# A change to a kernel

A Trainium2 kernel in Tile. Each change is traced through the code before it is run; then its result is given, and at the end why.

## The inputs

From the reference program:

~~~python
kernel_name = 'mk_adj_preln_d4_adj_256_35f1ef'
~~~

The reference program's inputs, by name, type and shape:

~~~text
x: float32 [128, 64, 256]
adj: int32 [128, 64, 64]
nodemask: float32 [128, 64]
L0_gnn_W: float32 [256, 256]
L0_gnn_a_src: float32 [4, 64]
L0_gnn_a_dst: float32 [4, 64]
L1_gnn_W: float32 [256, 256]
L1_gnn_a: float32 [512, 1]
L2_gnn_W_fwd: float32 [256, 256]
L2_gnn_W_bwd: float32 [256, 256]
L2_gnn_W_loop: float32 [256, 256]
L2_gnn_Wg_fwd: float32 [256, 256]
L2_gnn_Wg_bwd: float32 [256, 256]
L2_gnn_Wg_loop: float32 [256, 256]
L2_gnn_b_fwd: float32 [39, 256]
L2_gnn_b_bwd: float32 [39, 256]
L2_gnn_b_loop: float32 [1, 256]
L2_gnn_bg_fwd: float32 [39, 256]
L2_gnn_bg_bwd: float32 [39, 256]
L2_gnn_bg_loop: float32 [1, 256]
L3_gnn_weight: float32 [3, 256, 256]
L3_gnn_w_ih: float32 [768, 256]
L3_gnn_w_hh: float32 [768, 256]
L3_gnn_b_ih: float32 [768]
L3_gnn_b_hh: float32 [768]
~~~

## The kernel

This version passes the check below. Parts that the changes do not touch are left out, as marked.

~~~python
from contextlib import ExitStack
import concourse.bass as bass
import concourse.tile as tile
from concourse import mybir
from concourse._compat import with_exitstack
from concourse.masks import make_identity
F32 = mybir.dt.float32
I32 = mybir.dt.int32
AF = mybir.ActivationFunctionType
ALU = mybir.AluOpType
AX = mybir.AxisListType
PSUM = bass.MemoryType.PSUM
P = 128
N = 64
D = 256
K = D // P
G = 4
T = G * P
H, F = 4, 64
NEG0 = -1000000000.0
NEG1 = -9000000000000000.0
ALPHA = 0.2
EPS = 1e-5
BIG, TINY = 3.0e38, 1.0e-24
BOUND = 6.25
NREL = 39
RC = 5
LAYERS = 3
def rows(ap, p=P):
    return ap.rearrange("(k p) f -> p k f", p=p)
def over_partitions(ap, n):
    return bass.AP(tensor=ap.tensor, offset=ap.offset, ap=[[0, P], [1, n]])
def side_by_side(jobs):
    jobs = [[0.0, total, job] for job, total in jobs]
    while jobs:
        job = min(jobs, key=lambda j: j[0] / j[1])
        done = next(job[2], None)
        if done is None:
            jobs.remove(job)
        else:
            job[0] += done
def alone(job):
    while True:
        try:
            next(job)
        except StopIteration as end:
            return end.value
@with_exitstack
def kernel_body(
    ctx: ExitStack,
    tc: tile.TileContext,
    x: bass.AP,
# ... lines 53 to 57 left out
    a1: bass.AP,
    W_fwd: bass.AP,
    W_bwd: bass.AP,
    W_loop: bass.AP,
# ... lines 62 to 76 left out
):
    nc = tc.nc
    B = x.shape[0]
    NP = B * N // P
    NG = NP // G
    xr = x.rearrange("b n d -> (b n) d").rearrange("(t q) d -> q t d", q=P)
    ar = adj.rearrange("b n m -> (b n) m").rearrange("(t q) m -> q t m", q=P)
    tr = adj.rearrange("(u a g) i j -> a i u g j", a=2, g=2)
    outr = out.rearrange("b n d -> (b n) d").rearrange("(t q) d -> q t d", q=P)
    const = ctx.enter_context(tc.tile_pool(name="const", bufs=1))
    w0e = const.tile([P, K, D + 2 * H], F32, name="w0e")
    w1e = const.tile([P, K, D + 2], F32, name="w1e")
    ident = const.tile([P, P], F32, name="ident")
    mhalf = const.tile([P, G], F32, name="mhalf")
    same = const.tile([P, P], F32, name="same")
    diag = const.tile([P, N], F32, name="diag")
    amax = const.tile([P, NG], F32, name="amax")
    flag = const.tile([1, 1], I32, name="flag")
    wc = const.tile([P, LAYERS, K, 3 * D], F32, name="wc")
    whh = const.tile([P, K, 3 * D], F32, name="whh")
    bi = const.tile([P, 6], F32, name="bi")
    bh = const.tile([P, 6], F32, name="bh")
    brz = const.tile([P, 4], F32, name="brz")
    def layernorm_T(work, psum, src, hT, natural=None):
        st = work.tile([P, G, 6], F32, name="st")
        mv = work.tile([P, G, 2], F32, name="mv")
# ... lines 103 to 105 left out
        var = work.tile([P, G], F32, name="var")
        rstd = work.tile([P, G], F32, name="rstd")
# ... lines 108 to 110 left out
        hn = work.tile([P, G, D], F32, name="hn")
        for p in range(G):
            nc.vector.tensor_scalar(
                hn[:, p, :], src[:, p, :], mv[:, p, 0:1], rstd[:, p : p + 1],
                op0=ALU.subtract, op1=ALU.mult,
            )
        yield 0.3
        for k in range(K):
            pt = psum.tile([P, T], F32, name="tp")
            for p in range(G):
                nc.tensor.transpose(pt[:, p * P : (p + 1) * P], hn[:, p, k * P : (k + 1) * P], ident)
            nc.scalar.activation(hT[:, k, :], pt, AF.Relu)
        if natural is not None:
            nc.vector.tensor_scalar(natural, hn, 0.0, None, op0=ALU.max)
        yield 0.9
    def transpose_blocks(psum, dst, src, rblocks, scale=1.0):
        for k in range(K):
            for r0 in range(0, rblocks, 4):
                n = min(4, rblocks - r0)
                pt = psum.tile([P, T], F32, name="tp")
                for r in range(n):
                    nc.tensor.transpose(pt[:, r * P : (r + 1) * P], src[:, r0 + r, k * P : (k + 1) * P], ident)
                o = dst[:, k, r0 * P : (r0 + n) * P]
                if scale == 1.0:
                    nc.vector.tensor_copy(o, pt[:, : n * P])
                else:
                    nc.vector.tensor_scalar(o, pt[:, : n * P], scale, None, op0=ALU.mult)
    def relational_weights(work, psum, w, W, Wg, scale=1.0):
        wn = work.tile([P, K, D], F32, name="wn")
        gn = work.tile([P, K, D], F32, name="gn")
        nc.scalar.dma_start(wn, rows(W))
        nc.scalar.dma_start(gn, rows(Wg))
        gT = work.tile([P, K, D], F32, name="gT")
        transpose_blocks(psum, gT, gn, K)
        transpose_blocks(psum, w[:, :, :D], wn, K, scale)
        for f in range(K):
            pm = psum.tile([P, 512], F32, name="mm")
            for k in range(K):
                nc.tensor.matmul(
                    pm[:, :D], wn[:, k, f * P : (f + 1) * P], gT[:, k, :], start=(k == 0), stop=(k == K - 1)
                )
            nc.vector.tensor_copy(w[:, f, D:], pm[:, :D])
    def elu_add(work, src, o):
        em = work.tile([P, G, D], F32, name="em")
        nc.vector.tensor_scalar(em, o, 0.0, None, op0=ALU.min)
        nc.scalar.activation(em, em, AF.Exp)
        nc.vector.scalar_tensor_tensor(em, em, -1.0, o, op0=ALU.add, op1=ALU.max)
        nc.gpsimd.tensor_tensor(src, src, em, ALU.add)
    def block_diagonal(dst, src, scalar, op):
        for half in range(2):
            b = slice(half * N, (half + 1) * N)
            nc.vector.tensor_scalar(dst[b, :, b], src[b], scalar, None, op0=op)
    def values(work, psum, src, heads, we):
        fo = D // heads
        hT = work.tile([P, K, T], F32, name="hT")
        yield from layernorm_T(work, psum, src, hT)
        wh = work.tile([P, G, D + heads], F32, name="wh")
        wv = wh.rearrange("p g (h f) -> p g h f", h=heads)
        nc.gpsimd.memset(wv[:, :, :, fo:], 1.0)
        es = work.tile([P, G, 2 * heads], F32, name="es")
        for p in range(G):
            pm = psum.tile([P, 512], F32, name="mm")
            for k in range(K):
                nc.tensor.matmul(
                    pm[:, : D + 2 * heads], hT[:, k, p * P : (p + 1) * P], we[:, k, :],
                    start=(k == 0), stop=(k == K - 1),
                )
            nc.scalar.copy(wv[:, p, :, :fo], pm[:, :D].rearrange("p (h f) -> p h f", h=heads))
            nc.vector.tensor_copy(es[:, p, :], pm[:, D : D + 2 * heads])
            yield 0.9
        return wv, es
    def aggregate(work, psum, lhsT, wv, heads):
        fo = D // heads
        o = work.tile([P, G, heads, fo], F32, name="o")
        for p in range(G):
            po = psum.tile([P, 512], F32, name="mm")
            pv = po[:, : D + heads].rearrange("p (h f) -> p h f", h=heads)
            for h in range(heads):
                nc.tensor.matmul(pv[:, h, :], lhsT(p, h), wv[:, p, h, :], start=True, stop=True)
            rec = work.tile([P, heads], F32, name="rec")
            nc.vector.reciprocal(rec, pv[:, :, fo])
            nc.vector.tensor_tensor(
                o[:, p], pv[:, :, :fo], rec[:, :, None].to_broadcast([P, heads, fo]), ALU.mult
            )
            yield 0.9 if heads > 1 else 0.45
        return o.rearrange("p g h f -> p g (h f)")
    def along(psum, hnat, abd, aT, c):
        pa = psum.tile([P, T], F32, name="tp")
        for p in range(G):
            nc.tensor.matmul(
                pa[:, p * P : (p + 1) * P], hnat[:, p, c * P : (c + 1) * P], abd[:, p, :],
                start=True, stop=True,
            )
        nc.vector.tensor_copy(aT[:, c, :], pa)
        return 0.9
    def before_recurrence(work, psum, src, adjacency, abd):
        hT = work.tile([P, K, T], F32, name="hT")
        hnat = work.tile([P, G, D], F32, name="hnat")
        yield from layernorm_T(work, psum, src, hT, natural=hnat)
        block_diagonal(abd, adjacency, 0.0, ALU.not_equal)
        aT = work.tile([P, K, T], F32, name="aT")
        for c in range(K):
            yield along(psum, hnat, abd, aT, c)
        return hT, aT
    def recurrence(work, psum, start, src, abd, store):
        hT, aT = start
        class Gate:
            def __init__(self, name, chunk, n):
                self.pg = psum.tile([P, T], F32, name=name)
                self.chunk, self.n, self.done = chunk, n, 0
            def add(self, w, m, k):
                nc.tensor.matmul(
                    self.pg, w[:, k, self.chunk * P : (self.chunk + 1) * P], m[:, k, :],
                    start=(self.done == 0), stop=(self.done == self.n - 1),
                )
                self.done += 1
                return 0.86
        def back(hT, hnat, c, plus=None):
            pt = psum.tile([P, G, P], F32, name="tp")
            for p in range(G):
                nc.tensor.transpose(pt[:, p, :], hT[:, c, p * P : (p + 1) * P], ident)
            if plus is None:
                nc.vector.tensor_copy(hnat[:, :, c * P : (c + 1) * P], pt)
            else:
                nc.vector.tensor_tensor(hnat[:, :, c * P : (c + 1) * P], pt, plus[:, :, c * P : (c + 1) * P], ALU.add)
            return 0.45
        def update(c, pr, ph, pi, pz, hT, hnew):
            r = work.tile([P, T], F32, name="r")
            nc.scalar.activation(r, pr, AF.Tanh, bias=brz[:, c : c + 1], scale=0.5)
            t = work.tile([P, T], F32, name="t")
# ... lines 241 to 243 left out
            nt = work.tile([P, T], F32, name="nt")
            nc.scalar.activation(nt, t, AF.Tanh, bias=bi[:, 4 + c : 5 + c])
            d = work.tile([P, T], F32, name="d")
            nc.gpsimd.tensor_tensor(d, hT[:, c, :], nt, ALU.subtract)
            yield
            z = work.tile([P, T], F32, name="z")
# ... lines 250 to 253 left out
        for i in range(LAYERS):
            last = i == LAYERS - 1
            w = wc[:, i]
            hnew = work.tile([P, K, T], F32, name="hT")
# ... lines 258 to 282 left out
            hnat = work.tile([P, G, D], F32, name="hnat")
            yield back(hnew, hnat, 0, src if last else None)
            n = Gate("nn", 5, 2)
            yield n.add(w, aT, 0) + n.add(w, aT, 1)
            z = Gate("rz", 3, 4)
            second = update(1, r.pg, h.pg, n.pg, z.pg, hT, hnew)
            next(second)
            yield z.add(whh, hT, 0) + z.add(whh, hT, 1)
            if not last:
                new = work.tile([P, K, T], F32, name="aT")
                yield along(psum, hnat, abd, new, 0)
            yield z.add(w, aT, 0) + z.add(w, aT, 1)
            next(second)
            hT = hnew
            if not last:
                aT = new
        yield back(hT, hnat, 1, src)
        store(hnat)
    with ExitStack() as s1:
        once = s1.enter_context(tc.tile_pool(name="once", bufs=1))
        work = s1.enter_context(tc.tile_pool(name="work", bufs=2))
        psum = s1.enter_context(tc.tile_pool(name="psum", bufs=2, space=PSUM))
        class Layer:
            shared = {"hn": 2, "o": 2, "em": 1, "st": 4, "mv": 4, "var": 4, "rstd": 4, "rec": 4}
            def __init__(self, layer, pool, bufs):
                self.layer, self.pool, self.bufs = layer, pool, bufs
            def tile(self, shape, dtype, name):
                if name in self.shared:
                    return work.tile(shape, dtype, name=name, tag=name, bufs=self.shared[name])
                return self.pool.tile(shape, dtype, name=f"{name}{self.layer}", bufs=self.bufs.get(name, 1))
        W = [Layer(0, work, {"wh": 2, "es": 2, "fd": 2, "gd": 2}), Layer(1, work, {}), Layer(2, work, {"sg": 2})]
        nc.scalar.dma_start(w0e[:, :, :D], rows(W0))
        AT, XG, AG = [], [], []
        def load_group(g):
            at = work.tile([P, G // 2, 2, N], I32, name="at", bufs=3)
            for a in range(2):
                for u in range(G // 2):
                    nc.sync.dma_start(at[a * N : (a + 1) * N, u], tr[a][:, g * G // 2 + u])
            xg = work.tile([P, G, D], F32, name="xg", bufs=5)
            nc.sync.dma_start(xg, xr[:, g * G : (g + 1) * G, :])
            AT.append(at)
            XG.append(xg)
        def load_edges(g):
            ag = work.tile([P, G, N], I32, name="ag", bufs=3)
            nc.sync.dma_start(ag, ar[:, g * G : (g + 1) * G, :])
            AG.append(ag)
        load_group(0)
        nc.scalar.dma_start(w1e[:, :, :D], rows(W1))
        make_identity(nc, ident)
        nc.vector.memset(same, 0.0)
# ... lines 333 to 337 left out
        for w, heads, pieces in ((w0e, H, (a_src, a_dst)), (w1e, 1, (a1[:D], a1[D:]))):
            for i, a in enumerate(pieces):
                ab = once.tile([P, D], F32, name="ab")
                nc.scalar.dma_start(ab, over_partitions(a, D))
                wa = once.tile([P, K, D], F32, name="wa")
                nc.vector.tensor_tensor(wa, w[:, :, :D], ab[:, None, :].to_broadcast([P, K, D]), ALU.mult)
                nc.vector.tensor_reduce(
                    w[:, :, D + i * heads : D + (i + 1) * heads],
                    wa.rearrange("p k (h f) -> p k h f", h=heads), AX.X, ALU.add,
                )
        def blocks(name, n, copies=2):
            made = []
            for i in range(copies):
                t = once.tile([P, n, P], F32, name=f"{name}{i}")
                nc.gpsimd.memset(t, 0.0)
                made.append(t)
            return made
        EB = [blocks("eb0_", G * H, 1), blocks("eb1_", G)]
        OH = blocks("oh", G)
        ABD = blocks("abd", G)
        wl = once.tile([P, K, 2 * D], F32, name="wl")
        bl = once.tile([P, 2, K], F32, name="bl")
        def edge_bounds(g):
            at = AT[g]
            nc.vector.tensor_reduce(amax[:, g : g + 1], at, AX.XYZ, ALU.max)
            top = work.tile([P, G // 2, 2], F32, name="top")
            nc.vector.tensor_reduce(top, at, AX.X, ALU.max)
            nc.vector.tensor_scalar(top, top, 0.0, TINY, op0=ALU.is_le, op1=ALU.mult)
            m = work.tile([P, G // 2, 2, N], F32, name="m", bufs=1)
            nc.vector.tensor_scalar(m, at, 0.0, BIG, op0=ALU.is_gt, op1=ALU.mult)
            nc.vector.tensor_tensor(m, m, top[:, :, :, None].to_broadcast([P, G // 2, 2, N]), ALU.max)
            pt = psum.tile([P, T], F32, name="tp")
            for u in range(G // 2):
                nc.tensor.transpose(pt[:, u * P : (u + 1) * P], m[:, u].rearrange("p g j -> p (g j)"), ident)
            mt = work.tile([P, G, N], F32, name="mt", bufs=3)
            nc.scalar.copy(mt.rearrange("p g i -> p (g i)"), pt[:, : G * N])
            return mt
        def attention(g, layer, heads, we, mt):
            pool = W[layer]
            gh = G * heads
            src = XG[g]
            wv, es = yield from values(pool, psum, src, heads, we)
            fd = pool.tile([P, G, heads], F32, name="fd")
            gd = pool.tile([P, G, heads], F32, name="gd")
            nc.scalar.activation(fd, es[:, :, heads:], AF.Exp)
            nc.scalar.activation(gd, es[:, :, heads:], AF.Exp, scale=ALPHA)
            dg = pool.tile([P, gh, N], F32, name="dg")
            nc.gpsimd.tensor_tensor(
                dg.rearrange("p (g h) i -> p g h i", g=G),
                diag[:, None, None, :].to_broadcast([P, G, heads, N]),
                es[:, :, :heads, None].to_broadcast([P, G, heads, N]),
                ALU.mult,
            )
            yield 0.3
            t = pool.tile([P, gh, N], F32, name="t")
            step = 512 // N
            for c in range(0, gh, step):
                n = min(step, gh - c)
                pe = psum.tile([P, 512], F32, name="mm")
                nc.tensor.matmul(
                    pe[:, : n * N], same, dg[:, c : c + n, :].rearrange("p c i -> p (c i)"), start=True, stop=True
                )
                nc.scalar.activation(
                    t[:, c : c + n, :].rearrange("p c i -> p (c i)"), pe[:, : n * N], AF.Exp, scale=ALPHA - 1.0
                )
                yield 0.86
            flat = lambda d: d.rearrange("p g h -> p (g h)")[:, :, None].to_broadcast([P, gh, N])
            nc.vector.tensor_tensor(t, t, flat(gd), ALU.mult)
            nc.vector.tensor_tensor(t, t, flat(fd), ALU.max)
            eb = EB[layer][g % len(EB[layer])]
            for half in range(2):
                b = slice(half * N, (half + 1) * N)
                nc.vector.tensor_tensor(
                    eb[b, :, b].rearrange("p (g h) i -> p g h i", g=G),
                    t[b].rearrange("p (g h) i -> p g h i", g=G),
                    mt[b, :, None, :].to_broadcast([N, G, heads, N]),
                    ALU.min,
                )
            yield 0.3
            o = yield from aggregate(pool, psum, lambda p, h: eb[:, p * heads + h, :], wv, heads)
            elu_add(pool, src, o)
        def later_weights(prep):
            relational_weights(prep, psum, wl, W_loop, Wg_loop, 0.5)
            ihn = prep.tile([P, 6, D], F32, name="ihn")
            nc.scalar.dma_start(ihn, rows(w_ih))
            ihT = prep.tile([P, K, 3 * D], F32, name="ihT")
            transpose_blocks(psum, ihT, ihn, 6)
            hhn = prep.tile([P, 6, D], F32, name="ihn")
            nc.scalar.dma_start(hhn, rows(w_hh))
            transpose_blocks(psum, whh[:, :, : 2 * D], hhn[:, :4], 4)
            transpose_blocks(psum, whh[:, :, 2 * D :], hhn[:, 4:], 2, 0.5)
            for i in range(LAYERS):
                wn = prep.tile([P, K, D], F32, name="wn")
                nc.scalar.dma_start(wn, rows(weight[i]))
                wT = prep.tile([P, K, D], F32, name="gT")
                transpose_blocks(psum, wT, wn, K)
                for f in range(K):
                    for c0, c1 in ((0, 512), (512, 3 * D)):
                        pm = psum.tile([P, 512], F32, name="mm")
                        for k in range(K):
                            nc.tensor.matmul(
                                pm[:, : c1 - c0], wT[:, k, f * P : (f + 1) * P], ihT[:, k, c0:c1],
                                start=(k == 0), stop=(k == K - 1),
                            )
                        nc.vector.tensor_copy(wc[:, i, f, c0:c1], pm[:, : c1 - c0])
            with nc.allow_non_contiguous_dma(reason="biases onto partitions"):
                nc.scalar.dma_start(bl[:, 0, :], b_loop.rearrange("o (c p) -> p (o c)", p=P))
                nc.scalar.dma_start(bl[:, 1, :], bg_loop.rearrange("o (c p) -> p (o c)", p=P))
                nc.scalar.dma_start(bi, b_ih.rearrange("(c p) -> p c", p=P))
                nc.scalar.dma_start(bh, b_hh.rearrange("(c p) -> p c", p=P))
            nc.vector.tensor_scalar(bl, bl, 0.5, None, op0=ALU.mult)
            nc.vector.tensor_tensor(brz, bi[:, :4], bh[:, :4], ALU.add)
            nc.vector.tensor_scalar(brz, brz, 0.5, None, op0=ALU.mult)
            nc.vector.tensor_scalar(bh[:, 4:], bh[:, 4:], 0.5, None, op0=ALU.mult)
        def loop_relation(g):
            pool = W[2]
            src = XG[g]
            hT = pool.tile([P, K, T], F32, name="hT")
            yield from layernorm_T(pool, psum, src, hT)
            oh = OH[g % 2]
            block_diagonal(oh, AG[g], 1.0, ALU.is_equal)
            vT = pool.tile([P, K, T], F32, name="vT")
            for c in range(K):
                pgh = []
                for part in range(2):
                    pm = psum.tile([P, T], F32, name="mm")
                    col = part * D + c * P
                    for k in range(K):
                        nc.tensor.matmul(pm, wl[:, k, col : col + P], hT[:, k, :], start=(k == 0), stop=(k == K - 1))
                    pgh.append(pm)
                    yield 1.72
                sg = pool.tile([P, T], F32, name="sg")
                nc.scalar.activation(sg, pgh[1], AF.Tanh, bias=bl[:, 1, c : c + 1], scale=0.5)
                nc.scalar.activation(vT[:, c, :], pgh[0], AF.Identity, bias=bl[:, 0, c : c + 1])
                nc.vector.scalar_tensor_tensor(vT[:, c, :], sg, 1.0, vT[:, c, :], op0=ALU.add, op1=ALU.mult)
            v = pool.tile([P, G, D], F32, name="v")
            for q in range(G // 2):
                pt = psum.tile([P, 2, D], F32, name="tp")
                po = psum.tile([P, 2, D], F32, name="mm")
                ps = slice(2 * q, 2 * q + 2)
                for i in range(2):
                    p = 2 * q + i
                    for c in range(K):
                        nc.tensor.transpose(pt[:, i, c * P : (c + 1) * P], vT[:, c, p * P : (p + 1) * P], ident)
                nc.scalar.copy(v[:, ps, :], pt)
                yield 0.45
                for i in range(2):
                    p = 2 * q + i
                    nc.tensor.matmul(po[:, i, :], oh[:, p, :], v[:, p, :], start=True, stop=True)
                nc.vector.scalar_tensor_tensor(src[:, ps, :], po, 0.0, src[:, ps, :], op0=ALU.max, op1=ALU.add)
                yield 0.86
        START = []
        def relate(g):
            yield from loop_relation(g)
            START.append((yield from before_recurrence(W[3], psum, XG[g], AG[g], ABD[g % 2])))
        def recur(g):
            return recurrence(
                W[3], psum, START[g], XG[g], ABD[g % 2],
                lambda h: nc.sync.dma_start(outr[:, g * G : (g + 1) * G, :], h),
            )
        MT = []
        for step in range(NG + 3):
            if step + 1 < NG:
                load_group(step + 1)
            if 0 <= step - 1 < NG:
                load_edges(step - 1)
            jobs = []
            if step < NG:
                MT.append(edge_bounds(step))
                jobs.append((attention(step, 0, H, w0e, MT[step]), 10.6))
            if 0 <= step - 1 < NG:
                jobs.append((attention(step - 1, 1, 1, w1e, MT[step - 1]), 8.4))
            if 0 <= step - 2 < NG:
                jobs.append((relate(step - 2), 14.3))
            if 0 <= step - 3 < NG:
                jobs.append((recur(step - 3), 68.2))
            side_by_side(jobs)
            if step == 0:
                with tc.tile_pool(name="prep", bufs=1) as prep:
                    later_weights(prep)
                gru = s1.enter_context(tc.tile_pool(name="gru", bufs=2))
                W.append(Layer(3, gru, {"hT": 3, "hnat": 2, "aT": 2, "r": 2, "t": 2, "nt": 2, "z": 2, "d": 2}))
        wq = once.tile([P, K, 2 * H + 2], F32, name="wq")
        for k in range(K):
            nc.vector.tensor_tensor(wq[:, k, : 2 * H], w0e[:, k, D:], w0e[:, k, D:], ALU.mult)
            nc.vector.tensor_tensor(wq[:, k, 2 * H :], w1e[:, k, D:], w1e[:, k, D:], ALU.mult)
        ones = once.tile([P, 1], F32, name="ones")
        nc.vector.memset(ones, 1.0)
        pn = psum.tile([P, 512], F32, name="mm")
        for k in range(K):
            nc.tensor.matmul(pn[:1, : 2 * H + 2], ones, wq[:, k, :], start=(k == 0), stop=(k == K - 1))
        top2 = once.tile([1, 2], F32, name="top2")
        nc.vector.tensor_reduce(top2[:, 0:1], pn[:1, : 2 * H + 2], AX.X, ALU.max)
        nc.vector.tensor_scalar(top2[:, 0:1], top2[:, 0:1], 2.0 / BOUND, None, op0=ALU.mult)
        am = once.tile([P, 1], F32, name="am")
        nc.vector.tensor_reduce(am, amax, AX.X, ALU.max)
        pt = psum.tile([P, T], F32, name="tp")
        nc.tensor.transpose(pt[:1, :P], am, ident)
        nc.vector.tensor_reduce(top2[:, 1:2], pt[:1, :P], AX.X, ALU.max)
        amr = once.tile([1, 1], F32, name="amr")
        nc.vector.tensor_reduce(amr, top2, AX.X, ALU.max)
        nc.vector.tensor_scalar(flag, amr, 2.0, None, op0=ALU.is_ge)
    def general():
        with ExitStack() as s2:
            keep = s2.enter_context(tc.tile_pool(name="all", bufs=1))
            X = keep.tile([P, NP, D], F32, name="X")
            A = keep.tile([P, NP, N], I32, name="A")
# ... lines 545 to 548 left out
            with ExitStack() as s3:
                one = s3.enter_context(tc.tile_pool(name="gru1", bufs=1))
                work = s3.enter_context(tc.tile_pool(name="gru", bufs=2))
                psum = s3.enter_context(tc.tile_pool(name="gru_ps", bufs=2, space=PSUM))
                abd = one.tile([P, G, P], F32, name="abd")
# ... lines 554 to 560 left out
    def general_attention(X, A):
        with ExitStack() as s3:
            one = s3.enter_context(tc.tile_pool(name="att1", bufs=1))
            work = s3.enter_context(tc.tile_pool(name="att", bufs=1))
            psum = s3.enter_context(tc.tile_pool(name="att_ps", bufs=2, space=PSUM))
            eb = one.tile([P, G * H, P], F32, name="eb")
            nc.gpsimd.memset(eb, 0.0)
            neg = one.tile([P, 2], F32, name="neg")
            nc.vector.memset(neg[:, 0:1], NEG0)
            nc.vector.memset(neg[:, 1:2], NEG1)
            class Plain:
                def __init__(self, suffix):
                    self.suffix = suffix
                def tile(self, shape, dtype, name):
                    return work.tile(shape, dtype, name=name + self.suffix)
            for layer, heads, we in ((0, H, w0e), (1, 1, w1e)):
                pool = Plain(str(layer))
                gh = G * heads
                with tc.For_i(0, NP, G) as p0:
                    src = X[:, bass.ds(p0, G), :]
                    wv, es = alone(values(pool, psum, src, heads, we))
                    dg = pool.tile([P, gh, N], F32, name="dg")
# ... lines 583 to 588 left out
                    tv = pool.tile([P, gh, N], F32, name="t")
                    t4 = tv.rearrange("p (g h) j -> p g h j", g=G)
                    step = 512 // N
                    for c in range(0, gh, step):
                        n = min(step, gh - c)
                        pe = psum.tile([P, 512], F32, name="mm")
# ... lines 595 to 605 left out
                    off = pool.tile([P, G, N], I32, name="off")
# ... lines 607 to 612 left out
                    mx = pool.tile([P, gh], F32, name="mx")
                    nc.vector.tensor_reduce(mx, tv, AX.X, ALU.max)
                    nc.vector.tensor_tensor(tv, tv, mx[:, :, None].to_broadcast([P, gh, N]), ALU.subtract)
                    for half in range(2):
                        b = slice(half * N, (half + 1) * N)
                        nc.scalar.activation(eb[b, :gh, b], tv[b], AF.Exp)
                    ec = pool.tile([P, gh, P], F32, name="ec")
                    for c in range(0, gh, 4):
                        pt = psum.tile([P, T], F32, name="tp")
                        for h in range(4):
                            nc.tensor.transpose(pt[:, h * P : (h + 1) * P], eb[:, c + h, :], ident)
                        nc.vector.tensor_copy(ec[:, c : c + 4, :].rearrange("p h i -> p (h i)"), pt)
                    o = alone(aggregate(pool, psum, lambda p, h: ec[:, p * heads + h, :], wv, heads))
                    elu_add(pool, src, o)
    def all_relations(X, A):
        with ExitStack() as s2:
            keep = s2.enter_context(tc.tile_pool(name="rel1", bufs=1))
            work = s2.enter_context(tc.tile_pool(name="rel", bufs=2))
            psum = s2.enter_context(tc.tile_pool(name="rel_ps", bufs=2, space=PSUM))
            wf = keep.tile([P, K, 2 * D], F32, name="wf")
            wb = keep.tile([P, K, 2 * D], F32, name="wb")
            wl = keep.tile([P, K, 2 * D], F32, name="wl")
            relational_weights(keep, psum, wl, W_loop, Wg_loop)
            relational_weights(keep, psum, wf, W_fwd, Wg_fwd)
            relational_weights(keep, psum, wb, W_bwd, Wg_bwd)
            rel = keep.tile([P, NREL + 1], F32, name="rel")
            nc.gpsimd.iota(rel, pattern=[[1, NREL + 1]], base=1, channel_multiplier=0,
                           allow_small_or_imprecise_dtypes=True)
            AB = keep.tile([P, G, P], F32, name="AB")
            nc.vector.memset(AB, 0.0)
            chunks = [(wl, b_loop, bg_loop, False, 0, 0, 1)]
            for w, b, bg, turned in ((wf, b_fwd, bg_fwd, True), (wb, b_bwd, bg_bwd, False)):
                for r in range(0, NREL, RC):
                    chunks.append((w, b, bg, turned, 1, r, min(RC, NREL - r)))
            with tc.For_i(0, NP, G) as p0:
                xg = X[:, bass.ds(p0, G), :]
                hT = work.tile([P, K, T], F32, name="hT", bufs=1)
                alone(layernorm_T(work, psum, xg, hT))
                block_diagonal(AB, A[:, bass.ds(p0, G), :], 0.0, ALU.add)
                ABT = work.tile([P, G, P], F32, name="ABT", bufs=1)
                pt = psum.tile([P, T], F32, name="tp")
# ... lines 654 to 656 left out
                acc = [psum.tile([P, 512], F32, name=f"acc{p}", bufs=1) for p in range(G)]
                last_w, hg = None, None
                for c, (w, b, bg, turned, first, r, n) in enumerate(chunks):
                    if w is not last_w:
                        last_w = w
                        hg = work.tile([P, G, 2, D], F32, name="hg")
                        for p in range(G):
                            pm = psum.tile([P, 512], F32, name="mm")
# ... lines 665 to 670 left out
                    bt = work.tile([P, RC, D], F32, name="bt")
                    gt = work.tile([P, RC, D], F32, name="gt")
                    nc.sync.dma_start(bt[:, :n, :], over_partitions(b[r : r + n], n * D))
                    nc.scalar.dma_start(gt[:, :n, :], over_partitions(bg[r : r + n], n * D))
                    for p in range(G):
                        sg = work.tile([P, RC, D], F32, name="sg")
# ... lines 677 to 680 left out
                        v = work.tile([P, RC, D], F32, name="v")
# ... lines 682 to 685 left out
                        oh = work.tile([P, RC, P], F32, name="oh")
# ... lines 687 to 704 left out
_INS = [
# ... lines 706 to 710 left out
_OUTS = [((128, 64, 256), "float32")]
def kernel(**inputs):
# ... lines 713 to 718 left out
    arrays, args = {}, []
    for name in _INS:
        a = _np.ascontiguousarray(inputs[name])
        arrays[f"in_{name}_dram"] = a
        args.append(nc.dram_tensor(f"in_{name}_dram", a.shape, _mybir.dt.from_np(a.dtype), kind="ExternalInput").ap())
    for i, (shape, dtype) in enumerate(_OUTS):
        dt = _mybir.dt.from_np(_np.dtype(dtype))
        args.append(nc.dram_tensor(f"out_{i}_dram", shape, dt, kind="ExternalOutput").ap())
# ... lines 727 to 732 left out
~~~

## The check

Each version is built for the chip and then run in the instruction-level simulator with its race detector on. The run must end, and the outputs must be finite and agree with the reference within bounds. A version can fail by a data race, a semaphore race, a deadlock, NaN or inf, wrong values, a read of memory that it has not written, or a refusal by the build. The simulator fills memory that was never written with NaN and refuses most reads of bytes that still belong to an earlier tile. Tile gives a tile its slot at its first write; tiles of one tag take their slots in the order in which the code first writes them, while other ready work may be reordered; a deadlock over slots is found when the kernel is built.

## Change 1, to the kernel above

~~~diff
--- before.py
+++ after.py
@@ -1,3 +1,4 @@
+import itertools
 from contextlib import ExitStack
 import concourse.bass as bass
 import concourse.tile as tile
@@ -30,15 +31,22 @@
     return ap.rearrange("(k p) f -> p k f", p=p)
 def over_partitions(ap, n):
     return bass.AP(tensor=ap.tensor, offset=ap.offset, ap=[[0, P], [1, n]])
-def side_by_side(jobs):
-    jobs = [[0.0, total, job] for job, total in jobs]
-    while jobs:
-        job = min(jobs, key=lambda j: j[0] / j[1])
-        done = next(job[2], None)
-        if done is None:
-            jobs.remove(job)
-        else:
-            job[0] += done
+class Weave:
+    def __init__(self):
+        self.jobs, self.done = [], set()
+    def add(self, name, start, end, work, job, *after):
+        self.jobs.append([start, (end - start) / work, job, name, after])
+    def run(self):
+        while self.jobs:
+            job = min((j for j in self.jobs if self.done.issuperset(j[4])), key=lambda j: j[0])
+            work = next(job[2], None)
+            if work is None:
+                self.jobs.remove(job)
+                self.done.add(job[3])
+            else:
+                job[0] += work * job[1]
+def later(make, *args):
+    yield from make(*args)
 def alone(job):
     while True:
         try:
@@ -130,26 +138,24 @@
                 pt = psum.tile([P, T], F32, name="tp")
                 for r in range(n):
                     nc.tensor.transpose(pt[:, r * P : (r + 1) * P], src[:, r0 + r, k * P : (k + 1) * P], ident)
-                o = dst[:, k, r0 * P : (r0 + n) * P]
-                if scale == 1.0:
-                    nc.vector.tensor_copy(o, pt[:, : n * P])
-                else:
-                    nc.vector.tensor_scalar(o, pt[:, : n * P], scale, None, op0=ALU.mult)
+                nc.scalar.mul(dst[:, k, r0 * P : (r0 + n) * P], pt[:, : n * P], scale)
+                yield 0.11 * n
     def relational_weights(work, psum, w, W, Wg, scale=1.0):
         wn = work.tile([P, K, D], F32, name="wn")
         gn = work.tile([P, K, D], F32, name="gn")
-        nc.scalar.dma_start(wn, rows(W))
-        nc.scalar.dma_start(gn, rows(Wg))
+        nc.sync.dma_start(wn, rows(W))
+        nc.sync.dma_start(gn, rows(Wg))
         gT = work.tile([P, K, D], F32, name="gT")
-        transpose_blocks(psum, gT, gn, K)
-        transpose_blocks(psum, w[:, :, :D], wn, K, scale)
+        yield from transpose_blocks(psum, gT, gn, K)
+        yield from transpose_blocks(psum, w[:, :, :D], wn, K, scale)
         for f in range(K):
             pm = psum.tile([P, 512], F32, name="mm")
             for k in range(K):
                 nc.tensor.matmul(
                     pm[:, :D], wn[:, k, f * P : (f + 1) * P], gT[:, k, :], start=(k == 0), stop=(k == K - 1)
                 )
-            nc.vector.tensor_copy(w[:, f, D:], pm[:, :D])
+            nc.scalar.copy(w[:, f, D:], pm[:, :D])
+            yield 0.88
     def elu_add(work, src, o):
         em = work.tile([P, G, D], F32, name="em")
         nc.vector.tensor_scalar(em, o, 0.0, None, op0=ALU.min)
@@ -301,32 +307,42 @@
     with ExitStack() as s1:
         once = s1.enter_context(tc.tile_pool(name="once", bufs=1))
         work = s1.enter_context(tc.tile_pool(name="work", bufs=2))
-        psum = s1.enter_context(tc.tile_pool(name="psum", bufs=2, space=PSUM))
+        banks = s1.enter_context(tc.tile_pool(name="psum", bufs=2, space=PSUM))
+        class Banks:
+            turn = itertools.cycle(("mm", "tp", "rz", "nn"))
+            early = True
+            def tile(self, shape, dtype, name):
+                return banks.tile(shape, dtype, name=name, tag=next(self.turn) if self.early else name)
+        psum = Banks()
         class Layer:
-            shared = {"hn": 2, "o": 2, "em": 1, "st": 4, "mv": 4, "var": 4, "rstd": 4, "rec": 4}
+            place = {"em": "hn", "v": "hT"}
+            shared = {"hn": 3, "o": 3, "st": 4, "mv": 4, "var": 4, "rstd": 4, "rec": 4}
             def __init__(self, layer, pool, bufs):
                 self.layer, self.pool, self.bufs = layer, pool, bufs
             def tile(self, shape, dtype, name):
+                name = self.place.get(name, name)
                 if name in self.shared:
                     return work.tile(shape, dtype, name=name, tag=name, bufs=self.shared[name])
                 return self.pool.tile(shape, dtype, name=f"{name}{self.layer}", bufs=self.bufs.get(name, 1))
+        AHEAD = 3
         W = [Layer(0, work, {"wh": 2, "es": 2, "fd": 2, "gd": 2}), Layer(1, work, {}), Layer(2, work, {"sg": 2})]
         nc.scalar.dma_start(w0e[:, :, :D], rows(W0))
         AT, XG, AG = [], [], []
         def load_group(g):
+            xg = work.tile([P, G, D], F32, name="xg", bufs=6)
+            nc.sync.dma_start(xg, xr[:, g * G : (g + 1) * G, :])
             at = work.tile([P, G // 2, 2, N], I32, name="at", bufs=3)
             for a in range(2):
                 for u in range(G // 2):
                     nc.sync.dma_start(at[a * N : (a + 1) * N, u], tr[a][:, g * G // 2 + u])
-            xg = work.tile([P, G, D], F32, name="xg", bufs=5)
-            nc.sync.dma_start(xg, xr[:, g * G : (g + 1) * G, :])
             AT.append(at)
             XG.append(xg)
         def load_edges(g):
-            ag = work.tile([P, G, N], I32, name="ag", bufs=3)
+            ag = work.tile([P, G, N], I32, name="ag", bufs=4)
             nc.sync.dma_start(ag, ar[:, g * G : (g + 1) * G, :])
             AG.append(ag)
-        load_group(0)
+        for g in range(AHEAD):
+            load_group(g)
         nc.scalar.dma_start(w1e[:, :, :D], rows(W1))
         make_identity(nc, ident)
         nc.vector.memset(same, 0.0)
@@ -345,16 +361,13 @@
                     w[:, :, D + i * heads : D + (i + 1) * heads],
                     wa.rearrange("p k (h f) -> p k h f", h=heads), AX.X, ALU.add,
                 )
-        def blocks(name, n, copies=2):
-            made = []
-            for i in range(copies):
-                t = once.tile([P, n, P], F32, name=f"{name}{i}")
-                nc.gpsimd.memset(t, 0.0)
-                made.append(t)
-            return made
-        EB = [blocks("eb0_", G * H, 1), blocks("eb1_", G)]
-        OH = blocks("oh", G)
-        ABD = blocks("abd", G)
+        def blocks(name, n, pool=once):
+            t = pool.tile([P, n, P], F32, name=name)
+            nc.gpsimd.memset(t, 0.0)
+            return t
+        EB = [blocks("eb0", G * H), blocks("eb1", G)]
+        OH = [blocks(f"oh{i}", G) for i in range(2)]
+        ABD = [blocks(f"abd{i}", G) for i in range(2)]
         wl = once.tile([P, K, 2 * D], F32, name="wl")
         bl = once.tile([P, 2, K], F32, name="bl")
         def edge_bounds(g):
@@ -372,11 +385,14 @@
             mt = work.tile([P, G, N], F32, name="mt", bufs=3)
             nc.scalar.copy(mt.rearrange("p g i -> p (g i)"), pt[:, : G * N])
             return mt
-        def attention(g, layer, heads, we, mt):
-            pool = W[layer]
+        def attention(g, layer, heads, we, pool, eb):
             gh = G * heads
             src = XG[g]
             wv, es = yield from values(pool, psum, src, heads, we)
+            if layer == 0:
+                MT[g] = edge_bounds(g)
+                yield 0.22
+            mt = MT[g]
             fd = pool.tile([P, G, heads], F32, name="fd")
             gd = pool.tile([P, G, heads], F32, name="gd")
             nc.scalar.activation(fd, es[:, :, heads:], AF.Exp)
@@ -389,7 +405,7 @@
                 ALU.mult,
             )
             yield 0.3
-            t = pool.tile([P, gh, N], F32, name="t")
+            t = pool.tile([P, gh, N], F32, name="hT" if heads > 1 else "t")
             step = 512 // N
             for c in range(0, gh, step):
                 n = min(step, gh - c)
@@ -404,7 +420,6 @@
             flat = lambda d: d.rearrange("p g h -> p (g h)")[:, :, None].to_broadcast([P, gh, N])
             nc.vector.tensor_tensor(t, t, flat(gd), ALU.mult)
             nc.vector.tensor_tensor(t, t, flat(fd), ALU.max)
-            eb = EB[layer][g % len(EB[layer])]
             for half in range(2):
                 b = slice(half * N, (half + 1) * N)
                 nc.vector.tensor_tensor(
@@ -417,20 +432,29 @@
             o = yield from aggregate(pool, psum, lambda p, h: eb[:, p * heads + h, :], wv, heads)
             elu_add(pool, src, o)
         def later_weights(prep):
-            relational_weights(prep, psum, wl, W_loop, Wg_loop, 0.5)
+            yield from relational_weights(prep, psum, wl, W_loop, Wg_loop, 0.5)
+            with nc.allow_non_contiguous_dma(reason="biases onto partitions"):
+                nc.sync.dma_start(bl[:, 0, :], b_loop.rearrange("o (c p) -> p (o c)", p=P))
+                nc.sync.dma_start(bl[:, 1, :], bg_loop.rearrange("o (c p) -> p (o c)", p=P))
+                nc.sync.dma_start(bi, b_ih.rearrange("(c p) -> p c", p=P))
+                nc.sync.dma_start(bh, b_hh.rearrange("(c p) -> p c", p=P))
+            nc.vector.tensor_scalar(bl, bl, 0.5, None, op0=ALU.mult)
+            nc.vector.tensor_tensor(brz, bi[:, :4], bh[:, :4], ALU.add)
+            nc.vector.tensor_scalar(brz, brz, 0.5, None, op0=ALU.mult)
+            nc.vector.tensor_scalar(bh[:, 4:], bh[:, 4:], 0.5, None, op0=ALU.mult)
             ihn = prep.tile([P, 6, D], F32, name="ihn")
-            nc.scalar.dma_start(ihn, rows(w_ih))
+            nc.sync.dma_start(ihn, rows(w_ih))
             ihT = prep.tile([P, K, 3 * D], F32, name="ihT")
-            transpose_blocks(psum, ihT, ihn, 6)
+            yield from transpose_blocks(psum, ihT, ihn, 6)
             hhn = prep.tile([P, 6, D], F32, name="ihn")
-            nc.scalar.dma_start(hhn, rows(w_hh))
-            transpose_blocks(psum, whh[:, :, : 2 * D], hhn[:, :4], 4)
-            transpose_blocks(psum, whh[:, :, 2 * D :], hhn[:, 4:], 2, 0.5)
+            nc.sync.dma_start(hhn, rows(w_hh))
+            yield from transpose_blocks(psum, whh[:, :, : 2 * D], hhn[:, :4], 4)
+            yield from transpose_blocks(psum, whh[:, :, 2 * D :], hhn[:, 4:], 2, 0.5)
             for i in range(LAYERS):
                 wn = prep.tile([P, K, D], F32, name="wn")
-                nc.scalar.dma_start(wn, rows(weight[i]))
+                nc.sync.dma_start(wn, rows(weight[i]))
                 wT = prep.tile([P, K, D], F32, name="gT")
-                transpose_blocks(psum, wT, wn, K)
+                yield from transpose_blocks(psum, wT, wn, K)
                 for f in range(K):
                     for c0, c1 in ((0, 512), (512, 3 * D)):
                         pm = psum.tile([P, 512], F32, name="mm")
@@ -439,16 +463,8 @@
                                 pm[:, : c1 - c0], wT[:, k, f * P : (f + 1) * P], ihT[:, k, c0:c1],
                                 start=(k == 0), stop=(k == K - 1),
                             )
-                        nc.vector.tensor_copy(wc[:, i, f, c0:c1], pm[:, : c1 - c0])
-            with nc.allow_non_contiguous_dma(reason="biases onto partitions"):
-                nc.scalar.dma_start(bl[:, 0, :], b_loop.rearrange("o (c p) -> p (o c)", p=P))
-                nc.scalar.dma_start(bl[:, 1, :], bg_loop.rearrange("o (c p) -> p (o c)", p=P))
-                nc.scalar.dma_start(bi, b_ih.rearrange("(c p) -> p c", p=P))
-                nc.scalar.dma_start(bh, b_hh.rearrange("(c p) -> p c", p=P))
-            nc.vector.tensor_scalar(bl, bl, 0.5, None, op0=ALU.mult)
-            nc.vector.tensor_tensor(brz, bi[:, :4], bh[:, :4], ALU.add)
-            nc.vector.tensor_scalar(brz, brz, 0.5, None, op0=ALU.mult)
-            nc.vector.tensor_scalar(bh[:, 4:], bh[:, 4:], 0.5, None, op0=ALU.mult)
+                        nc.scalar.copy(wc[:, i, f, c0:c1], pm[:, : c1 - c0])
+                        yield 0.86 * (c1 - c0) / 256
         def loop_relation(g):
             pool = W[2]
             src = XG[g]
@@ -465,11 +481,11 @@
                     for k in range(K):
                         nc.tensor.matmul(pm, wl[:, k, col : col + P], hT[:, k, :], start=(k == 0), stop=(k == K - 1))
                     pgh.append(pm)
-                    yield 1.72
                 sg = pool.tile([P, T], F32, name="sg")
                 nc.scalar.activation(sg, pgh[1], AF.Tanh, bias=bl[:, 1, c : c + 1], scale=0.5)
                 nc.scalar.activation(vT[:, c, :], pgh[0], AF.Identity, bias=bl[:, 0, c : c + 1])
                 nc.vector.scalar_tensor_tensor(vT[:, c, :], sg, 1.0, vT[:, c, :], op0=ALU.add, op1=ALU.mult)
+                yield 3.44
             v = pool.tile([P, G, D], F32, name="v")
             for q in range(G // 2):
                 pt = psum.tile([P, 2, D], F32, name="tp")
@@ -486,37 +502,60 @@
                     nc.tensor.matmul(po[:, i, :], oh[:, p, :], v[:, p, :], start=True, stop=True)
                 nc.vector.scalar_tensor_tensor(src[:, ps, :], po, 0.0, src[:, ps, :], op0=ALU.max, op1=ALU.add)
                 yield 0.86
-        START = []
-        def relate(g):
+        MT, START = {}, {}
+        prep = ExitStack()
+        early = prep.enter_context(tc.tile_pool(name="prep", bufs=1))
+        EARLY = [Layer("0e", early, {}), Layer("1e", early, {})]
+        EBE = [blocks("eb0e", G * H, early), blocks("eb1e", G, early)]
+        def first_layer(g, spare):
+            if g >= AHEAD:
+                load_group(g)
+                yield 0.01
+            yield from attention(g, 0, H, w0e, *((EARLY[0], EBE[0]) if spare else (W[0], EB[0])))
+        def second_layer(g, spare):
+            yield from attention(g, 1, 1, w1e, *((EARLY[1], EBE[1]) if spare else (W[1], EB[1])))
+        def third_layer(g, spare):
+            load_edges(g)
+            yield 0.01
             yield from loop_relation(g)
-            START.append((yield from before_recurrence(W[3], psum, XG[g], AG[g], ABD[g % 2])))
+        def before(g):
+            if g == 0:
+                prep.close()
+                psum.early = False
+                W.append(Layer(3, s1.enter_context(tc.tile_pool(name="gru", bufs=2)),
+                               {"hT": 3, "hnat": 2, "aT": 2, "r": 2, "t": 2, "nt": 2, "z": 2, "d": 2}))
+            START[g] = yield from before_recurrence(W[3], psum, XG[g], AG[g], ABD[g % 2])
         def recur(g):
             return recurrence(
-                W[3], psum, START[g], XG[g], ABD[g % 2],
+                W[3], psum, START.pop(g), XG[g], ABD[g % 2],
                 lambda h: nc.sync.dma_start(outr[:, g * G : (g + 1) * G, :], h),
             )
-        MT = []
-        for step in range(NG + 3):
-            if step + 1 < NG:
-                load_group(step + 1)
-            if 0 <= step - 1 < NG:
-                load_edges(step - 1)
-            jobs = []
-            if step < NG:
-                MT.append(edge_bounds(step))
-                jobs.append((attention(step, 0, H, w0e, MT[step]), 10.6))
-            if 0 <= step - 1 < NG:
-                jobs.append((attention(step - 1, 1, 1, w1e, MT[step - 1]), 8.4))
-            if 0 <= step - 2 < NG:
-                jobs.append((relate(step - 2), 14.3))
-            if 0 <= step - 3 < NG:
-                jobs.append((recur(step - 3), 68.2))
-            side_by_side(jobs)
-            if step == 0:
-                with tc.tile_pool(name="prep", bufs=1) as prep:
-                    later_weights(prep)
-                gru = s1.enter_context(tc.tile_pool(name="gru", bufs=2))
-                W.append(Layer(3, gru, {"hT": 3, "hnat": 2, "aT": 2, "r": 2, "t": 2, "nt": 2, "z": 2, "d": 2}))
+        plan = Weave()
+        plan.add("weights", 8.0, 95.0, 24.0, later_weights(early))
+        first_recurrence, period = 106.0, 93.0
+        users = {}
+        for g in range(NG):
+            if g < AHEAD:
+                at = ((0, 36, 66, 96), (6, 46, 82, 96, 125), (36, 72, 105, 125, 165))[g]
+                spans = [at[0:2], at[1:3], at[-2:]]
+            else:
+                at = 75.0 + 98.0 * (g - AHEAD)
+                spans = [(at + 73.0 * i, at + 73.0 * (i + 1)) for i in range(3)]
+            for i, (make, work_of) in enumerate(((first_layer, 11.0), (second_layer, 8.6), (third_layer, 10.6))):
+                spare = g == 1 and i < 2
+                after = [(g, i - 1)] if i > 0 else []
+                if not spare:
+                    if i in users:
+                        after.append(users[i])
+                    users[i] = (g, i)
+                plan.add((g, i), *spans[i], work_of, make(g, spare), *after)
+            at = first_recurrence + g * period
+            after = [(g, 2)] + ([("recur", g - 2)] if g > 1 else [])
+            if g == 0:
+                after += ["weights", (1, 0), (1, 1)]
+            plan.add(("before", g), at - (10.0 if g == 0 else 24.0), at, 3.3, before(g), *after)
+            plan.add(("recur", g), at, at + period, 68.0, later(recur, g), *([("recur", g - 1)] if g else []), ("before", g))
+        plan.run()
         wq = once.tile([P, K, 2 * H + 2], F32, name="wq")
         for k in range(K):
             nc.vector.tensor_tensor(wq[:, k, : 2 * H], w0e[:, k, D:], w0e[:, k, D:], ALU.mult)
@@ -632,9 +671,9 @@
             wf = keep.tile([P, K, 2 * D], F32, name="wf")
             wb = keep.tile([P, K, 2 * D], F32, name="wb")
             wl = keep.tile([P, K, 2 * D], F32, name="wl")
-            relational_weights(keep, psum, wl, W_loop, Wg_loop)
-            relational_weights(keep, psum, wf, W_fwd, Wg_fwd)
-            relational_weights(keep, psum, wb, W_bwd, Wg_bwd)
+            alone(relational_weights(keep, psum, wl, W_loop, Wg_loop))
+            alone(relational_weights(keep, psum, wf, W_fwd, Wg_fwd))
+            alone(relational_weights(keep, psum, wb, W_bwd, Wg_bwd))
             rel = keep.tile([P, NREL + 1], F32, name="rel")
             nc.gpsimd.iota(rel, pattern=[[1, NREL + 1]], base=1, channel_multiplier=0,
                            allow_small_or_imprecise_dtypes=True)
~~~

### Trace

1. Hunks in order.
 - `Weave` replaces `side_by_side`: always runs the ready job with the smallest virtual time. `later` delays `recur`.
 - `transpose_blocks`, `relational_weights` become generators; PSUM evacuation moves to ScalarE, loads to the sync queue.
 - `Banks`: early PSUM tiles rotate over tags mm, tp, rz, nn (2 banks each).
 - `Layer`: `em` uses tag hn, `v` uses tag hT2; hn and o get 3 slots, xg 6, ag 4; three groups are loaded ahead.
 - One eb0 and one eb1, plus EBE and EARLY tiles in pool prep.
 - `edge_bounds` moves inside attention; layer 0's `t` uses tag hT0.
 - `later_weights` loads biases earlier; `loop_relation` yields after both pgh banks are read.
 - A plan with explicit dependencies; prep closes in `before(0)`. `all_relations` wraps its calls in `alone`.

2. Does any generator now get called without being run? Printed callers of `relational_weights` are the `yield from` in `later_weights` and three `alone(...)`. Each `transpose_blocks` printed is under `yield from`. The partly left out functions could hold another call; that is not guessed at.

3. Engine legality. `nc.scalar.mul(dst, pt, scale)` and `nc.scalar.copy` read fp32 PSUM and write fp32 SBUF, which the Trainium skill's PSUM page allows ScalarE. GpSimd gets only SBUF memsets.

4. Plan arguments. B=128, so NP=64, NG=16. `after` tuples name (g,i), "weights", ("before",g), ("recur",g). Edges lead from earlier stages or smaller g only, so `min` always finds a ready job. g=0: spans (0,36),(36,66),(66,96). g=1: (6,46),(46,82),(96,125). g=2: (36,72),(72,105),(125,165). g=3 starts at 75.

5. List indices. `load_group(g)` appends for g>=3 inside (g,0), chained through `users[0]`; groups 0 to 2 are preloaded. `load_edges` appends in (g,2), never spare, so chained from 0. MT[g] is set in (g,0), read in (g,1), which depends on it. START[g] is set before `recur(g)` pops it. W[3] is appended in `before(0)`, ahead of every other use, since `before(1)` has key 175.

6. Are wl and bl written before `(0,2)` reads them, with no edge from "weights"? Weights run at 87/24=3.625 per unit from 8. The relational part sums to 0.44+0.44+1.76=2.64, so wl is complete near 17.6, and the bias loads are issued in the following resumption. `(0,2)` starts at 66. wc and whh are all written in "weights", on which `before(0)` depends; total yield is about 22.1, ending near 88.

7. Space, per partition in bytes. const about 30272 (wc 18432, whh 6144, the rest small). once: ab 1024, wa 2048, eb0 8192, eb1 2048, oh 4096, abd 4096, wl 4096, small 256: 25856. work: at 3072, xg 24576, ag 4096, top 64, m 1024, mt 3072, hn and o 12288 each, statistics 896, layer 0 17024, layer 1 10368, layer 2 12288: 101056. Base 157184. With gru 49152: 206336. With prep: weights 18432, EARLY[0] 12608, EARLY[1] 10368, EBE 10240, giving 51648 and a peak of 208832. The limit is about 208 KiB. About 4,000 bytes stay free on the printed tiles; the former version reached 207360. It fits, though not widely.

8. Prep lifetime. Users of early are "weights", (1,0), (1,1), and `before(0)` lists all three. `gru` opens only after `prep.close()`, so the pool stack nests.

9. Slot rule: it is enough that a tile's first write follows, in code order, the last access of the tile `bufs` earlier. hT0: hT is last read by the matmuls in `values`, then `t` is written; W[0] users are serial. hT2: all hT matmuls come before `nc.scalar.copy(v...)`. Both tiles are 4096 bytes, and eb and t readers finish before the next chained job.

10. hn, 3 slots, shared by every layernorm and `em`. Could three later hn tiles be written while one waits over `yield 0.3`? First trips: em of (0,0) at 36.8, hn of (2,0) at 36.98, hn of (0,1) at 37.05; (2,0) transposes at 37.96 and (0,1) at 38.09. No fourth falls between. Middle: with s the start of (g,0), events modulo 98 lie at 0 (hn), 48 (em, hn) and 73 (em, hn). A `before` waits 0.3*24/3.3=2.2, so at most two others come in. Its reads precede the third. At 96 both `before(0)` and (1,2) wait under 1 each, and em of (2,1) is at 104.1.

11. o, 3 slots: first writes 25, 34, 59, 61, 73.5, 97; ends 37, 47, 65, 73, 81, 104. The fourth at 61 follows 37, the fifth at 73.5 follows 47, the sixth at 97 follows 65. Steady state has one per layer.

12. at3 is loaded after (2,0), which follows (0,0). mt3 is written near 109, after (0,1) near 65; mt4 near 207, after (1,1). xg6 loads at 369, `recur(0)` ends near 199; xg15 loads at 1251, `recur(9)` ends at 1036. ag4 at 319 follows `before(0)`.

13. PSUM. Does the early rotation hold a bank across a yield? `values`, `aggregate`, weights and `edge_bounds` finish with their tile before yielding. `pgh` holds two consecutive tags and yields after both are read. `po` is allocated before `yield 0.45` but first written after it, and a slot is taken at first write. The switch to names precedes any Gate, so rz and nn then belong to the recurrence alone.

14. hT3 (3), hnat3 (2), aT3 (2) with `before(g+1)` overlapping `recur(g)`. It starts 69 of 93 into it, about 50.4 of 68 work; layer 2 begins near 46.7. hT order is S, A0, A1, then S' and A2 in either order: S' needs S or A0 finished, A2 likewise, and both are. aT: T' near 58.4 needs n0, read last in layer 1. hnat: N' near 53.6 needs N0; N2 near 62 needs N1. N' is finished by its second `along` near 63.2, before `recur(g+1)` writes its own. Update lines are partly left out; the printed ends support this order.

15. Last trip. (15,2) ends near 1471, `before(15)` starts at 1477, on time. ABD[g%2] is rewritten only after `("recur", g - 2)`. OH and single eb buffers are rewritten by chained jobs, with Tile ordering the accesses; off-diagonal zeros survive, including in EBE.

16. Forecast. No printed line gives a fault. The riskiest access is the peak with prep open (208832 bytes), followed by the start hT written during the preceding recurrence, closed by `at - (10.0 if g == 0 else 24.0)`. Residual risk is the space margin and left-out lines. The version is expected to pass.

Verdict before the run: it passes the check (chance of passing: 82 in 100).

### Result

The version passed the check. It also gave the right result on a Trainium2 chip.

## Why change 1 passed

A near version deadlocked:

~~~text
DeadlockException: Deadlock detected!
Tile wh1_708 (needed by I-709, InstMemset from kernel.py::168) is waiting for a slot of tag 'wh1' (without tag= or offset=, a tile's tag is its name) of pool 'work' (bufs=1); all of that tag's slots are held by wh1_600.
Tile xg_2798 (needed by I-2799, InstDMACopy from kernel.py::324) is waiting for a slot of tag 'xg' (without tag= or offset=, a tile's tag is its name) of pool 'work' (bufs=6); all of that tag's slots are held by xg_1585, xg_2173, xg_81, xg_88, xg_924, xg_95.
[cut]
~~~

From that version to this one (the hunks that bear on the fault; 4 others are left out):

~~~diff
--- before.py
+++ after.py
@@ -32,13 +32,20 @@
 def over_partitions(ap, n):
     return bass.AP(tensor=ap.tensor, offset=ap.offset, ap=[[0, P], [1, n]])
-def weave(jobs):
-    jobs = [[start, (end - start) / work, job] for start, end, work, job in jobs]
-    while jobs:
-        job = min(jobs, key=lambda j: j[0])
-        done = next(job[2], None)
-        if done is None:
-            jobs.remove(job)
-        else:
-            job[0] += done * job[1]
+class Weave:
+    def __init__(self):
+        self.jobs, self.done = [], set()
+    def add(self, name, start, end, work, job, *after):
+        self.jobs.append([start, (end - start) / work, job, name, after])
+    def run(self):
+        while self.jobs:
+            job = min((j for j in self.jobs if self.done.issuperset(j[4])), key=lambda j: j[0])
+            work = next(job[2], None)
+            if work is None:
+                self.jobs.remove(job)
+                self.done.add(job[3])
+            else:
+                job[0] += work * job[1]
+def later(make, *args):
+    yield from make(*args)
 def alone(job):
     while True:
@@ -494,14 +503,17 @@
                 nc.vector.scalar_tensor_tensor(src[:, ps, :], po, 0.0, src[:, ps, :], op0=ALU.max, op1=ALU.add)
                 yield 0.86
-        MT, START = [], []
-        def first_layer(g):
+        MT, START = {}, {}
+        prep = ExitStack()
+        early = prep.enter_context(tc.tile_pool(name="prep", bufs=1))
+        EARLY = [Layer("0e", early, {}), Layer("1e", early, {})]
+        EBE = [blocks("eb0e", G * H, early), blocks("eb1e", G, early)]
+        def first_layer(g, spare):
             if g >= AHEAD:
                 load_group(g)
                 yield 0.01
-            spare = g == 1
-            yield from attention(g, 0, H, w0e, EARLY[0] if spare else W[0], EARLY[1] if spare else EB[0])
-        def second_layer(g):
-            yield from attention(g, 1, 1, w1e, W[1], EB[1])
-        def third_layer(g):
+            yield from attention(g, 0, H, w0e, *((EARLY[0], EBE[0]) if spare else (W[0], EB[0])))
+        def second_layer(g, spare):
+            yield from attention(g, 1, 1, w1e, *((EARLY[1], EBE[1]) if spare else (W[1], EB[1])))
+        def third_layer(g, spare):
             load_edges(g)
             yield 0.01
@@ -509,32 +521,40 @@
         def before(g):
             if g == 0:
-                EARLY[2].close()
+                prep.close()
+                psum.early = False
                 W.append(Layer(3, s1.enter_context(tc.tile_pool(name="gru", bufs=2)),
                                {"hT": 3, "hnat": 2, "aT": 2, "r": 2, "t": 2, "nt": 2, "z": 2, "d": 2}))
-            START.append((yield from before_recurrence(W[3], psum, XG[g], AG[g], ABD[g % 2])))
-        def recurrences():
-            for g in range(NG):
-                psum.early = False
-                yield from recurrence(
-                    W[3], psum, START[g], XG[g], ABD[g % 2],
-                    lambda h: nc.sync.dma_start(outr[:, g * G : (g + 1) * G, :], h),
-                )
-        prep = ExitStack()
-        early = prep.enter_context(tc.tile_pool(name="prep", bufs=1))
-        EARLY = [Layer("0b", early, {}), blocks("eb0b", G * H, early), prep]
-        R0, TAU = 112.0, 93.0
-        jobs = [(8.0, 95.0, 24.0, later_weights(early)), (R0, R0 + NG * TAU, NG * 68.0, recurrences())]
+            START[g] = yield from before_recurrence(W[3], psum, XG[g], AG[g], ABD[g % 2])
+        def recur(g):
+            return recurrence(
+                W[3], psum, START.pop(g), XG[g], ABD[g % 2],
+                lambda h: nc.sync.dma_start(outr[:, g * G : (g + 1) * G, :], h),
+            )
+        plan = Weave()
+        plan.add("weights", 8.0, 95.0, 24.0, later_weights(early))
+        first_recurrence, period = 106.0, 93.0
+        users = {}
         for g in range(NG):
             if g < AHEAD:
-                at = ((0, 36, 70, 100), (6, 46, 84, 125), (14, 60, 108, 165))[g]
-                spans = list(zip(at[:3], at[1:]))
+                at = ((0, 36, 66, 96), (6, 46, 82, 96, 125), (36, 72, 105, 125, 165))[g]
+                spans = [at[0:2], at[1:3], at[-2:]]
             else:
-                first = 75.0 + 98.0 * (g - AHEAD)
-                spans = [(first + 73.0 * i, first + 73.0 * (i + 1)) for i in range(3)]
-            for (start, end), work_of, layer in zip(spans, (11.0, 8.6, 10.6), (first_layer, second_layer, third_layer)):
-                jobs.append((start, end, work_of, layer(g)))
-            start = R0 + g * TAU
-            jobs.append((start - (12.0 if g == 0 else 24.0), start - 0.1, 3.3, before(g)))
-        weave(jobs)
+                at = 75.0 + 98.0 * (g - AHEAD)
+                spans = [(at + 73.0 * i, at + 73.0 * (i + 1)) for i in range(3)]
+            for i, (make, work_of) in enumerate(((first_layer, 11.0), (second_layer, 8.6), (third_layer, 10.6))):
+                spare = g == 1 and i < 2
+                after = [(g, i - 1)] if i > 0 else []
+                if not spare:
+                    if i in users:
+                        after.append(users[i])
+                    users[i] = (g, i)
+                plan.add((g, i), *spans[i], work_of, make(g, spare), *after)
+            at = first_recurrence + g * period
+            after = [(g, 2)] + ([("recur", g - 2)] if g > 1 else [])
+            if g == 0:
+                after += ["weights", (1, 0), (1, 1)]
+            plan.add(("before", g), at - (10.0 if g == 0 else 24.0), at, 3.3, before(g), *after)
+            plan.add(("recur", g), at, at + period, 68.0, later(recur, g), *([("recur", g - 1)] if g else []), ("before", g))
+        plan.run()
         wq = once.tile([P, K, 2 * H + 2], F32, name="wq")
         for k in range(K):
~~~

The easiest place to break was layer 1's single-slot tiles: `Layer(1, work, {})` gives tag wh1 one slot. A second group must not write it while an earlier group still has code-order reads of it in `aggregate`.

The near version ran every `second_layer` on `W[1], EB[1]` with no edges. Group 0 spanned 36 to 70 and group 1 began at 46. By its printed rates, group 1 reaches the `wv` memset near 52.6, while group 0's `aggregate` ends near 69. The message fits: wh1_708, needed by I-709, an InstMemset, waits while wh1_600 holds the only slot. Those are likely groups 1 and 0. The xg_2798 wait is likely downstream: its load, likely group 6's at 369, is written after group 0's recurrence, due to end at 205.

Here `spare = g == 1 and i < 2` sends group 1 to `EARLY[1], EBE[1]`. `after.append(users[i])`, enforced by `self.done.issuperset(j[4])`, serializes all other users of W[0], W[1] and W[2]. `before(0)` waits for "weights", `(1, 0)` and `(1, 1)` before `prep.close()`.

The deciding rule, from the check's text and the message: slots go in code order, and it is enough that each new tile finds a slot whose reads are all written earlier; where it does not, the build can deadlock.

The trace in hindsight. The forecast was right. Step 9 decided it: it states the slot rule and relies on chained jobs, but names only hT0, hT2, eb and t. The wh1 tile and the move of group 1 to `EARLY[1]` are never tested, so the near version's fault is closed only in general; step 8 lists the early users. Recounted, the space sums (208832 peak, about 4,000 free), the weights' end near 88 and the first-trip times all hold. One figure in step 10 is false: by the printed yields layer 1's `em` comes after 8.36 of 8.6 work, near 46 modulo 98 and not at 48, where only the hn of the third layer falls; at most two others still come in during the 2.2 wait, so its conclusion stands. The pass settles the doubts about space, the three hn and o slots, and the hT3, hnat3 and aT3 order. Step 14's "near 46.7" rested on left-out lines (by them it is near 45.3); step 2 left calls there open.

To carry over. When generator jobs that share bufs=1 tags are interleaved by time estimates, check for every tag that two overlapping jobs either have separate tiles, or finish with their tile before yielding, or have an explicit edge putting all of the first job's reads before the second job's first write.
